# A change to a kernel

A Trainium2 kernel in raw Bass. Each change is traced through the code before it is run; then its result is given, and at the end why.

## The inputs

The reference program's inputs, by name, type and shape:

~~~text
x: float32 [8, 128, 512]
ctx_4096: float32 [8, 128, 512]
mask_1x1xSxS2_bk0: bool [1, 1, 128, 128]
mask_Bx1x4096_ff1: float32 [8, 1, 512]
g_xattn: float32 [2]
g_ffn: float32 [2]
L0_xattn_Wq: float32 [512, 4096]
L0_xattn_Wk: float32 [512, 1024]
L0_xattn_Wv: float32 [512, 1024]
L0_xattn_Wo: float32 [4096, 512]
L0_ffn_W_base: float32 [512, 512]
L0_ffn_b_base: float32 [512]
L0_ffn_lora_A: float32 [16, 8, 512]
L0_ffn_lora_B: float32 [16, 512, 8]
L0_ffn_router_W: float32 [16, 512]
L0_ffn_router_b: float32 [16]
L0_ffn_domain_prior: float32 [16]
L0_ffn_active: int32 [4]
L1_xattn_Wq: float32 [64, 128]
L1_xattn_bq: float32 [64]
L1_xattn_Wk: float32 [64, 128]
L1_xattn_bk: float32 [64]
L1_xattn_Wv: float32 [64, 128]
L1_xattn_bv: float32 [64]
L1_xattn_Wo: float32 [128, 64]
L1_xattn_bo: float32 [128]
L1_ffn_W_gate: float32 [512, 8]
L1_ffn_b_gate: float32 [8]
L1_ffn_W_e: float32 [8, 512, 512]
L1_ffn_b_e: float32 [8, 512]
~~~

## The kernel

This version passes the check below. Parts that the changes do not touch are left out, as marked.

~~~python
from contextlib import ExitStack
import concourse.bass as bass
from concourse import mybir
F32 = mybir.dt.float32
F32R = mybir.dt.float32r
U8 = mybir.dt.uint8
I32 = mybir.dt.int32
U32 = mybir.dt.uint32
ALU = mybir.AluOpType
ACT = mybir.ActivationFunctionType
AX = mybir.AxisListType
P = 128
B = 8
D = 512
KT = D // P
N = B * P
# ... lines 17 to 28 left out
EX = 8
TOP = 2
NT = (TOP * N + EX * (P - 1)) // P
NC = NT + 1
FIRST = 2
VN = PATCH * VA
CREDIT = 4
INV_SQRT_DH = float(1.0 / DH**0.5)
# ... lines 37 to 39 left out
def flamingo_gated_two_layers(nc, x, ctx, ctx_t, mask_tq, mask_b, g_xattn, g_ffn, wq0, wk0, wv0, wo0,
# ... lines 41 to 43 left out
    with ExitStack() as stack:
# ... lines 45 to 50 left out
        def sb(name, shape, dt=F32):
            size = 4
            for n in shape[1:]:
                size *= n
            if dt is U8:
                size //= 4
            at = place[0]
            place[0] = at + (size + 31) // 32 * 32
            assert place[0] <= base + ARENA, (name, place[0] - base)
            return nc.alloc_sbuf_tensor_at(name, shape, dt, offset=at)
# ... lines 61 to 65 left out
        X = sb("X", [P, B, D])
# ... lines 67 to 72 left out
        ident = sb("ident", [P, P])
# ... lines 74 to 78 left out
        ones = sb("ones", [P, P])
# ... lines 80 to 90 left out
        active_i = sb("active_i", [P, 4], I32)
# ... lines 92 to 133 left out
        at_lo = sb("at_lo", [P, 2, G * P], F32R)
        rot_a = sb("rot_a", [P, 2, D])
        rot_b = sb("rot_b", [P, 2, D])
        end_2 = place[0]
        place[0] = at_1
        wb_raw = sb("wb_raw", [P, KT, D])
        wb_hi = sb("wb_hi", [P, KT, D], F32R)
        wb_lo = sb("wb_lo", [P, KT, D], F32R)
        ZR = P + ET
        ar_raw = sb("ar_raw", [P, KT, ZR])
        ar_hi = sb("ar_hi", [P, KT, ZR], F32R)
        ar_lo = sb("ar_lo", [P, KT, ZR], F32R)
        lb = sb("lb", [P, D])
        bb = sb("bb", [P, D])
        bbg = sb("bbg", [P, D])
        ht_hi = sb("ht_hi", [P, 2, D], F32R)
        ht_lo = sb("ht_lo", [P, 2, D], F32R)
        t_b = sb("t_b", [P, 2, D])
        z_w = sb("z_w", [P, 2, P])
        z_wt = sb("z_wt", [P, 2, P])
        lg = sb("lg", [P, 2, ET])
        lg_max = sb("lg_max", [P, 2])
        lg_e = sb("lg_e", [P, 2, ET])
        lg_n = sb("lg_n", [P, 2, ET])
        lg_sum = sb("lg_sum", [P, 2])
        lg_inv = sb("lg_inv", [P, 2])
        alpha = sb("alpha", [P, 2, ET])
        assert place[0] <= at_2
        place[0] = at_1
        w_raw = [sb(f"w_raw{e}", [P, KT, D]) for e in range(EX)]
        place[0] = at_1
        y_in = over("y_in", [P, B, TOP, D])
        w_lo = sb("w_lo", [P, EX, KT, D], F32R)
        at_w_hi = place[0]
        w_hi = sb("w_hi", [P, EX, KT, D], F32R)
        r_d = sb("r_d", [P, 3, D])
        at_h2 = place[0]
        h2 = sb("h2", [P, 2, D])
        gl = sb("gl", [P, B, EX])
        rank_a = sb("rank_a", [P, B, EX, EX])
        rank_b = sb("rank_b", [P, B, EX, EX])
        rank = sb("rank", [P, B, EX])
        sel = sb("sel", [P, B, EX], F32R)
        route = sb("route", [P, P + NC + 1 + B * TOP + 2 * NC])
        tri_raw = over("tri_raw", [P, P])
        tri = sb("tri", [P, P], F32R)
        ones_r = sb("ones_r", [P, P], F32R)
        t_e = sb("t_e", [P, EX])
        t_before = sb("t_before", [P, EX])
        t_upto = sb("t_upto", [P, EX])
        real = sb("real", [P, TOP, NC])
        real_f = sb("real_f", [P, TOP, 3])
        real_i = sb("real_i", [P, TOP * 3], I32)
# ... lines 187 to 194 stand in the diff
        second = sb("second", [P, NC])
        padding = sb("padding", [P, NC])
        upto = sb("upto", [P, NC])
        gather_i = sb("gather_i", [P, NC], U32)
        scatter_i = sb("scatter_i", [P, NC], U32)
        iota_lo, bounds = route[:, 0:P], route[:, P:P + NC + 1]
        entry = route[:, P + NC + 1:P + NC + 1 + B * TOP]
        spare = route[:, P + NC + 1 + B * TOP:P + 2 * NC + 1 + B * TOP]
        tile_no = route[:, P + 2 * NC + 1 + B * TOP:P + 3 * NC + 1 + B * TOP]
        place[0] = at_h
        gx_hi = sb("gx_hi", [P, 2, KT, P], F32R)
        place[0] = at_h2
        gx_lo = sb("gx_lo", [P, 2, KT, P], F32R)
        place[0] = at_xt
        rows_in = sb("rows_in", [P, 3, D])
        hot = sb("hot", [P, B * TOP, P], F32R)
        tile_hot = sb("tile_hot", [P, B * TOP, NC], F32R)
        be_b = sb("be_b", [P, EX, D])
        assert place[0] <= at_xt + 8 * KT * N
        place[0] = at_xt + 4 * KT * N
        h3 = sb("h3", [P, 4, D])
        assert place[0] <= at_xt + 8 * KT * N
        place[0] = at_1 + 24 * KT * D + 7680
        q3 = sb("q3", [P, 2, 2, D], F32R)
        assert place[0] <= at_w_hi
        place[0] = at_w_hi + 8 * KT * D
        k3 = sb("k3", [P, 2, D], F32R)
        qk_hi = sb("qk_hi", [P, D], F32R)
        keep = sb("keep", [P, 2, D])
        mask_8 = over("mask_8", [B, D])
        p_w = sb("p_w", [P, 2, D])
        v_pad = sb("v_pad", [P, 2 * H1 * VN + E1 + H1])
        assert place[0] >= at_w_hi + 24 * KT * D
        mask_bb = sb("mask_bb", [P, B, D])
        ctx_s = sb("ctx_s", [P, 2, D])
        assert place[0] <= at_h2
        place[0] = at_h2
        pen = sb("pen", [B, PATCH, HG, P])
        qk_raw = sb("qk_raw", [P, D])
        qk_lo = sb("qk_lo", [P, D], F32R)
        place[0] = at_1 + 8 * KT * D
        o_t = sb("o_t", [P, B, D])
        s_max = sb("s_max", [P, 2, 4])
        s_sub = sb("s_sub", [P, 2, D])
        p_t = sb("p_t", [P, 2, D])
        o_inv = sb("o_inv", [P, 2, PATCH * H1])
        o_n = sb("o_n", [P, 2, PATCH * E1])
        assert place[0] <= at_1 + 24 * KT * D
        place[0] = at_xt
        k_blk = sb("k_blk", [P, 2, 2, PATCH, HG, P], F32R)
        assert place[0] <= at_xt + 8 * KT * N
        ps = stack.enter_context(nc.psum_tensor("ps", [P, 8, 512], F32))
        h_rows = nc.dram_tensor("h_rows", (1 + N, D), F32).ap()
        y_rows = nc.dram_tensor("y_rows", (TOP * N + NC * P, D), F32).ap()
# ... lines 249 to 273 left out
        s2_mm, mx_ok, sb_ok, p_ok = sem("s2_mm"), sem("mx_ok"), sem("sb_ok"), sem("p_ok")
# ... lines 275 to 279 left out
        wel_v, rank_mm, slot_ok, hot_ok, list_mm = (sem("wel_v"), sem("rank_mm"), sem("slot_ok"), sem("hot_ok"),
                                                           sem("list_mm"))
# ... lines 282 to 306 left out
        def bcast(t, n):
            return t.unsqueeze(1).to_broadcast([t.shape[0], n, t.shape[-1]])
# ... lines 309 to 313 left out
        def _(sp):
# ... lines 315 to 323 left out
            def load_x(k):
                sp.dma_start(X[:, 2 * k:2 * k + 2, :], x[2 * k:2 * k + 2].rearrange("b t d -> t b d")).then_inc(x_in[k], 16)
# ... lines 326 to 423 left out
            yv = y_rows[0:TOP * N].rearrange("(k b p) d -> p b k d", k=TOP, b=B)
            def tiles_up_to(n):
                few = (n + 1) * N // P
                return [sp.value_load(real_i[0:1, 3 * n + j:3 * n + j + 1], min_val=16 * ((few - j + 2) // 3), max_val=16 * ((NT - j + 2) // 3))
                        for j in range(3)]
            sp.wait_ge(real_ok, CREDIT + TOP + 2)
# ... lines 430 to 438 left out
            for b in range(B):
                sp.wait_ge(x4_ok, CREDIT + b + 1)
                sp.dma_start(out[b], X[:, b, :]).then_inc(out_done, 16)
            for j in range(3):
                sp.wait_ge(y_out[j], 16 * ((NT - j + 2) // 3))
            sp.wait_ge(out_done, 16 * B)
        @block.gpsimd
        def _(gp):
# ... lines 447 to 450 left out
            nc.gpsimd.memset(ones[:, :], 1.0).then_inc(ones_ok, 1)
            nc.gpsimd.memset(v_ones[:, :, :, :], 1.0).then_inc(ones_ok, 1)
            gp.wait_ge(ones_ok, CREDIT + 3)
            def row_scale(n, b, j):
                gp.wait_ge(aggr_ok, CREDIT + B * n + b + 1)
                nc.gpsimd.tensor_tensor(var_eps[:, j:j + 1], mean_var[:, j, 1:2], ln_eps[:, :], ALU.add).then_inc(eps_ok, 1)
# ... lines 457 to 473 left out
            def rope_sum(g, r):
# ... lines 475 to 480 left out
                nc.gpsimd.tensor_tensor(dst, rot_a[:, r % 2, :], rot_b[:, r % 2, :], ALU.add).then_inc(rope_ok, 1)
# ... lines 482 to 524 left out
            def mixed(b, j):
                gp.wait_ge(tb_ok, CREDIT + b + 1)
                nc.gpsimd.tensor_tensor(X[:, b, :], X[:, b, :], t_b[:, j, :], ALU.add).then_inc(x2_ok, 1)
# ... lines 528 to 530 left out
            def keys(b, first=0, end=H1):
                for u in range(first, end):
# ... lines 533 to 537 left out
                    nc.gpsimd.tensor_tensor(k_blk[0:PARTS, b % 2, g, patch, :, :], bcast(k3[0:PARTS, g, patch * P:(patch + 1) * P].bitcast(F32), HG),
                                            diag[0:PARTS, 0:HG].unsqueeze(2).to_broadcast([PARTS, HG, P]), ALU.mult).then_inc(kb_ok, 1)
# ... lines 540 to 570 left out
            def masked(b):
                gp.wait_ge(gelu_ok, CREDIT + b + 1)
                nc.gpsimd.tensor_tensor(o_t[0:E1, b, :], o_t[0:E1, b, :], mask_bb[0:E1, b, :], ALU.mult).then_inc(om_ok, 1)
# ... lines 574 to 597 left out
            for i in range(NT):
                if i + 4 < NT:
# ... lines 600 to 604 left out
        def _(ac):
            small = [
                (ident[:, :], c_ident), (cos[:, :], c_cos), (sin[:, :], c_sin), (mask8[:, :], mask_tq),
# ... lines 608 to 671 left out
            def group(g, p, odd, last=False, first=False):
                for k in range(G):
                    wo_split(g, k)
                if not odd and not first:
# ... lines 676 to 712 left out
            group(0, 0, False, first=True)
# ... lines 714 to 726 left out
            def zeros(b):
# ... lines 728 to 730 left out
                for n in range(2 * b, min(2 * b + 2, PADS)):
                    part = v_pad[:, n * size:(n + 1) * size].rearrange("p (c n) -> p c n", n=size // 5)
                    nc.scalar.activation(part, bcast(ident[:, 0:size // 5], 5), ACT.Copy, scale=0.0).then_inc(va_ok, 1)
# ... lines 734 to 759 left out
            def batch(b, j, first=False, more=True):
                for u in range(H1):
# ... lines 762 to 766 left out
                    elif not first:
# ... lines 768 to 770 left out
                    if u == 5 and not first:
# ... lines 772 to 774 left out
            batch(0, 0, first=True)
# ... lines 776 to 807 left out
            def relu(i):
# ... lines 809 to 811 left out
                nc.scalar.activation(r_d[:, i % 3, :], ps[:, 4 + i % 4, :], ACT.Relu, scale=1.0 / TOP).then_inc(r_ok, 1)
            rows_hi(0)
            for i in range(NT):
                if i + 1 < NT:
# ... lines 816 to 818 left out
        def _(ve):
# ... lines 820 to 823 left out
            def row_stats(n, b, j, ready, before=0):
                ve.wait_ge(ready, 16 if n == 0 else CREDIT + before + b + 1)
                nc.vector.bn_stats(stats[:, j, :], X[:, b, :]).then_inc(stat_ok, 1)
# ... lines 827 to 829 left out
            def normalise(b, j, done, rows=h):
                nc.vector.tensor_scalar(rows[:, j, :], X[:, b, :], mean[:, bass.ds(b, 1)], rstd[:, bass.ds(b, 1)],
                                        ALU.subtract, ALU.mult).then_inc(done, 1)
# ... lines 833 to 847 left out
            nc.vector.tensor_scalar(prior_e[:, :], prior_b[:, :], 1e-12, None, ALU.add).then_inc(prep_v, 1)
# ... lines 849 to 854 left out
            def rotate(g, r):
# ... lines 856 to 861 left out
                nc.vector.tensor_tensor(heads(rot_a[:, r % 2, :]), heads(bank), bcast(cos[:, :], 4), ALU.mult)
                nc.vector.tensor_tensor(heads(rot_b[0:64, r % 2, :]), heads(bank[64:128, :]), bcast(sin[64:128, :], 4), ALU.mult)
                nc.vector.tensor_tensor(heads(rot_b[64:128, r % 2, :]), heads(bank[0:64, :]), bcast(sin[0:64, :], 4),
                                        ALU.mult).then_inc(rot_ok, 1)
# ... lines 866 to 892 left out
            nc.vector.tensor_scalar(cap[:, :], ps[:, 7, 0:P], 0.5, TINY, ALU.is_lt, ALU.mult).then_inc(prep_v, 1)
            ve.wait_ge(prep_v, CREDIT + step)
            nc.vector.scalar_tensor_tensor(cap[:, :], maskf[:, :], BIG, cap[:, :], ALU.mult, ALU.add).then_inc(cap_ok, 1)
# ... lines 896 to 903 left out
            def mixed(b, j):
                ve.wait_ge(y_mm, CREDIT + b + 1)
                ve.wait_ge(x2_ok, CREDIT + b - 1)
                nc.vector.scalar_tensor_tensor(t_b[:, j, :], ps[:, 4 + j, :], tanh_g[:, 2:3], bbg[:, :], ALU.mult, ALU.add).then_inc(tb_ok, 1)
            def mix(b, j, first=False, last=False):
                ve.wait_ge(z_mm, CREDIT + b + 1)
                nc.vector.tensor_tensor(lg[:, j, :], ps[:, 2 + j, P:ZR], route_bias[:, :], ALU.add).then_inc(lg_ok, 1)
                ve.wait_ge(lg_ok, CREDIT + b + 1)
                nc.vector.tensor_reduce(lg_max[:, j:j + 1], lg[:, j, :], AX.X, ALU.max, negate=True).then_inc(lgm_ok, 1)
# ... lines 913 to 916 left out
                if not last and not first:
                    mix_lo(b + 1, 1 - j)
                ve.wait_ge(lge_ok, CREDIT + b + 1)
                nc.vector.tensor_tensor_reduce(out=lg_n[:, j, :], in0=lg_e[:, j, :], in1=count[:, 4, :], scale=1.0, scalar=0.0,
                                               op0=ALU.mult, op1=ALU.add, accum_out=lg_sum[:, j:j + 1]).then_inc(lgs_ok, 1)
# ... lines 922 to 924 left out
                nc.vector.tensor_scalar(alpha[:, j, :], lg_n[:, j, :], lg_inv[:, j:j + 1], 2.0, ALU.mult, ALU.mult).then_inc(al2_ok, 1)
                ve.wait_ge(al2_ok, CREDIT + b + 1)
                nc.vector.tensor_tensor(z_w[:, j, :].rearrange("p (e r) -> p e r", e=ET),
                                        ps[:, 2 + j, 0:P].rearrange("p (e r) -> p e r", e=ET),
                                        alpha[:, j, :].unsqueeze(2).to_broadcast([P, ET, RANK]), ALU.mult).then_inc(zw_ok, 1)
                if not first:
                    mixed(b - 1, 1 - j)
            def group(g, last=False):
                def mask(b):
                    ve.wait_ge(ex_ok, CREDIT + B * g + b + 1)
                    ve.wait_ge(pv_mm, CREDIT + B * g + b - 1)
                    nc.vector.tensor_tensor(heads(e_w[:, b % 2, :]), heads(ps[:, 2 + b % 2, :]), bcast(cap[:, :], G),
                                            ALU.min).then_inc(e_ok, 1)
                def scale(b):
# ... lines 939 to 944 left out
                    nc.vector.tensor_tensor(attn[:, b % 2, :].rearrange("p (a c n) -> p a c n", a=2, c=2), o[:, :, :, 0:P],
                                            inv.unsqueeze(3).to_broadcast([P, 2, 2, P]), ALU.mult).then_inc(at_ok, 1)
# ... lines 947 to 951 left out
                def add(b):
                    ve.wait_ge(wo_mm, CREDIT + B * g + b + 1)
                    nc.vector.tensor_tensor(X[:, b, :], ps[:, 7, :], X[:, b, :], ALU.add).then_inc(x1_ok, 1)
# ... lines 955 to 965 left out
                for b in range(1, B):
# ... lines 967 to 971 left out
                    add(b - 1)
# ... lines 973 to 978 left out
                else:
                    mix(0, 0, first=True)
                add(B - 1)
# ... lines 982 to 984 left out
            for k in range(4):
                nc.vector.scalar_tensor_tensor(count[:, k + 1, :], iota[:, :], active_f[:, k:k + 1], count[:, k, :],
                                               ALU.is_equal, ALU.add).then_inc(prep_v, 1)
                ve.wait_ge(prep_v, CREDIT + step + k + 1)
            step += 4
            nc.vector.tensor_scalar(absent[:, :], count[:, 4, :], 0.5, BIG, ALU.is_gt, ALU.mult).then_inc(prep_v, 1)
            ve.wait_ge(gates_ok, CREDIT + 1)
            nc.vector.tensor_tensor(route_1[:, :], log_prior[:, :], rb[:, :], ALU.add).then_inc(prep_v, 1)
            ve.wait_ge(prep_v, CREDIT + step + 2)
            nc.vector.tensor_scalar(absent2[:, :], absent[:, :], -BIG, None, ALU.add).then_inc(prep_v, 1)
            ve.wait_ge(prep_v, CREDIT + step + 3)
            nc.vector.tensor_tensor(route_bias[:, :], route_1[:, :], absent2[:, :], ALU.add).then_inc(prep_v, 1)
# ... lines 997 to 999 left out
            nc.vector.tensor_scalar(bbg[:, :], bb[:, :], tanh_g[:, 2:3], None, ALU.mult).then_inc(bbg_ok, 1)
# ... lines 1001 to 1007 left out
            def evict(b, j, bank=0):
# ... lines 1009 to 1011 left out
                nc.vector.scalar_tensor_tensor(qk_raw[:, :], ps[:, bank, :], bqk[:, 0:1], keep[:, j, :], ALU.add, ALU.mult).then_inc(qk_ev, 1)
            def values(b, j):
                ve.wait_ge(vc_mm, CREDIT + b + 1)
                blocks = v_pad[:, j * H1 * VN:j * H1 * VN + H1 * (VN + DH)].rearrange("p (n c) -> p n c", c=VN + DH)
                nc.vector.tensor_tensor(blocks[:, :, 0:VN].rearrange("p n (a w) -> p n a w", w=VA)[:, :, :, 0:DH],
                                        ps[:, 1, 0:PATCH * E1].rearrange("p (a h d) -> p h a d", a=PATCH, h=H1),
                                        bv1_b[:, :].rearrange("p (h d) -> p h d", h=H1).unsqueeze(2).to_broadcast([P, H1, PATCH, DH]),
                                        ALU.add).then_inc(cv_ok, 1)
            def row_max(b, u):
                ve.wait_ge(s2_mm, CREDIT + 8 * b + u + 1)
                nc.vector.tensor_reduce(s_max[:, u % 2, :], heads(ps[:, 2 + u % 2, :]), AX.X, ALU.max).then_inc(mx_ok, 1)
# ... lines 1023 to 1027 left out
            def over_sums(b, j):
# ... lines 1029 to 1032 left out
                nc.vector.tensor_tensor(o_n[:, j, :].rearrange("p (a h d) -> p a h d", a=PATCH, h=H1),
                                        o[:, :, 0:E1].rearrange("p a (h d) -> p a h d", h=H1),
                                        o_inv[:, j, :].rearrange("p (a h) -> p a h", a=PATCH).unsqueeze(3).to_broadcast([P, PATCH, H1, DH]),
                                        ALU.mult).then_inc(on_ok, 1)
            def batch(b, j, first=False, more=True, last=False):
                for u in range(H1):
                    row_max(b, u)
                    less_max(b, u)
                    if u == 0 and more and not first:
# ... lines 1042 to 1045 left out
                    if u == 3 and not first:
# ... lines 1047 to 1055 left out
            for b in range(2, B):
# ... lines 1057 to 1059 left out
                if b == 2:
                    ve.wait_ge(pen_raw, 16)
                    nc.vector.tensor_scalar(mask_8[:, :], mask_8[:, :], 0.0, MASKED, ALU.is_gt, ALU.mult).then_inc(pen_ok, 1)
                    ve.wait_ge(pen_ok, CREDIT + 2)
                    nc.vector.tensor_scalar(pen[:, :, :, :], mask_8[:, :].rearrange("b (a k) -> b a k", a=PATCH).unsqueeze(2).to_broadcast([B, PATCH, HG, P]),
                                            -MASKED, None, ALU.add).then_inc(pen_ok, 1)
                if b == B - 2:
                    nc.vector.memset(wo1g[E1:P, :], 0.0).then_inc(wo1_ok, 1)
                    ve.wait_ge(wo1_ok, CREDIT + 1)
                    nc.vector.tensor_scalar(wo1g[0:E1 + 1, :], wo1[:, :], tanh_g[0:E1 + 1, 1:2], None, ALU.mult).then_inc(wo1_ok, 1)
# ... lines 1070 to 1084 left out
            batch(0, 0, first=True)
            for b in range(1, B):
                batch(b, b % 2, more=b + 2 < B, last=b == B - 1)
            def masked(b):
                ve.wait_ge(gelu_ok, CREDIT + b + 1)
                nc.vector.tensor_tensor(o_t[0:E1, b, :], o_t[0:E1, b, :], mask_bb[0:E1, b, :], ALU.mult).then_inc(keep_ok, 1)
# ... lines 1091 to 1093 left out
            def attended(b, j):
                ve.wait_ge(c2_mm, CREDIT + b + 1)
                nc.vector.tensor_tensor(X[:, b, :], ps[:, OUT_BANK[b], :], X[:, b, :], ALU.add).then_inc(x3_ok, 1)
                row_stats(3, b, j, x3_ok)
            def final_rows(b, j):
                ve.wait_ge(rstd_ok, CREDIT + B * 3 + b + 1)
                nc.vector.tensor_scalar(final_row(b), X[:, b, :], mean[:, b:b + 1], rstd[:, b:b + 1],
                                        ALU.subtract, ALU.mult).then_inc(h_ok, 1)
            def expert_lo(n):
                ve.wait_ge(weh_ok, hi_count(n))
                e, k = divmod(n, KT)
                nc.vector.tensor_tensor(w_lo[:, e, k, :], w_raw[e][:, k, :], w_hi[:, e, k, :].bitcast(F32), ALU.subtract).then_inc(wel_v, 1)
            attended(0, 0)
            for b in range(1, B):
                attended(b, b % 2)
                final_rows(b - 1, 1 - b % 2)
            final_rows(B - 1, 1)
            def choose(half):
                at = slice(EARLY, B) if half else slice(0, EARLY)
                n = at.stop - at.start
                done = CREDIT + 6 * half
                ve.wait_ge(gate_mm, CREDIT + at.stop)
                nc.vector.tensor_tensor(gl[:, at, :], ps[:, 6 + half, 0:n * EX].rearrange("p (b e) -> p b e", b=n),
                                        bcast(bg[:, :], n), ALU.add).then_inc(rank_ok, 1)
                ve.wait_ge(rank_ok, done + 1)
                other = gl[:, at, :].unsqueeze(2).to_broadcast([P, n, EX, EX])
                mine = gl[:, at, :].unsqueeze(3).to_broadcast([P, n, EX, EX])
                nc.vector.tensor_tensor(rank_b[:, at, :, :], other, mine, ALU.is_equal).then_inc(rank_ok, 1)
                nc.vector.tensor_tensor(rank_a[:, at, :, :], other, mine, ALU.is_gt).then_inc(rank_ok, 1)
                ve.wait_ge(rank_ok, done + 2)
                nc.vector.tensor_tensor(rank_b[:, at, :, :], rank_b[:, at, :, :], lower[:, :, :].unsqueeze(1).to_broadcast([P, n, EX, EX]),
                                        ALU.mult).then_inc(rank_ok, 1)
                ve.wait_ge(rank_ok, done + 4)
                nc.vector.tensor_tensor(rank_a[:, at, :, :], rank_a[:, at, :, :], rank_b[:, at, :, :], ALU.add).then_inc(rank_ok, 1)
                ve.wait_ge(rank_ok, done + 5)
                nc.vector.tensor_reduce(rank[:, at, :], rank_a[:, at, :, :], AX.X, ALU.add).then_inc(rank_ok, 1)
                ve.wait_ge(rank_ok, done + 6)
                nc.vector.tensor_scalar(sel[:, at, :], rank[:, at, :], TOP - 0.5, None, ALU.is_lt).then_inc(sel_ok, 1)
            choose(0)
            choose(1)
            ve.wait_ge(rank_mm, CREDIT + 1)
            filled = rank_a[:, 0, :, :]
            nc.vector.tensor_tensor(filled, ps[:, 0, 0:EX].unsqueeze(2).to_broadcast([P, EX, EX]),
                                    bounds[:, 0:EX].unsqueeze(1).to_broadcast([P, EX, EX]), ALU.is_gt).then_inc(slot_ok, 1)
            ve.wait_ge(slot_ok, CREDIT + 1)
            nc.vector.tensor_reduce(t_e[:, :], filled, AX.X, ALU.add).then_inc(slot_ok, 1)
            ve.wait_ge(slot_ok, CREDIT + 2)
            earlier = rank_a[:, 1, :, :]
            nc.vector.tensor_tensor(earlier, lower[:, :, :], t_e[:, :].unsqueeze(1).to_broadcast([P, EX, EX]), ALU.mult).then_inc(slot_ok, 1)
            ve.wait_ge(slot_ok, CREDIT + 3)
            nc.vector.tensor_reduce(t_before[:, :], earlier, AX.X, ALU.add).then_inc(slot_ok, 1)
            ve.wait_ge(slot_ok, CREDIT + 4)
            ve.wait_ge(rank_mm, CREDIT + 2)
            nc.vector.scalar_tensor_tensor(slot[:, :, :], bcast(t_before[:, :], B), float(P),
                                           ps[:, 2, 0:64].rearrange("p (b e) -> p b e", b=B), ALU.mult, ALU.add).then_inc(slot_ok, 1)
            ve.wait_ge(slot_ok, CREDIT + 5)
            nc.vector.tensor_tensor(slot[:, :, :], slot[:, :, :], sel[:, :, :].bitcast(F32), ALU.mult).then_inc(slot_ok, 1)
            ve.wait_ge(slot_ok, CREDIT + 6)
            by_expert = slot2[:, :].rearrange("p (b k) -> p k b", b=B)
            nc.vector.tensor_reduce(both[:, :], slot[:, :, :], AX.X, ALU.add).then_inc(slot_ok, 1)
            nc.vector.tensor_reduce(by_expert[:, 1, :], slot[:, :, :], AX.X, ALU.max).then_inc(slot_ok, 1)
# ... lines 1155 to 1169 stand in the diff
                nc.vector.tensor_tensor(hot[:, at, :], bcast(iota_lo, KT), slot_lo[:, at].unsqueeze(2).to_broadcast([P, KT, P]),
                                        ALU.is_equal).then_inc(hot_ok, 1)
            at = slice(0, NT)
            ve.wait_ge(list_mm, CREDIT + 1)
            nc.vector.tensor_copy(upto[:, :], ps[:, 3, 128:128 + NC]).then_inc(slot_ok, 1)
            ve.wait_ge(slot_ok, CREDIT + 13)
            nc.vector.tensor_tensor(listed[:, at], upto[:, 0:NT], upto[:, 1:NC], ALU.subtract).then_inc(slot_ok, 1)
            ve.wait_ge(slot_ok, CREDIT + 14)
            nc.vector.tensor_scalar(second[:, at], listed[:, at], N + 0.5, -float(N), ALU.is_gt, ALU.mult).then_inc(slot_ok, 1)
            nc.vector.scalar_tensor_tensor(padding[:, at], listed[:, at], 0.5, spare[:, at], ALU.is_lt, ALU.mult).then_inc(slot_ok, 1)
            ve.wait_ge(slot_ok, CREDIT + 15)
            nc.vector.tensor_tensor(gather_i[:, at], second[:, at], listed[:, at], ALU.add).then_inc(slot_ok, 1)
            ve.wait_ge(slot_ok, CREDIT + 16)
            nc.vector.scalar_tensor_tensor(scatter_i[:, at], listed[:, at], -1.0, padding[:, at], ALU.add, ALU.add).then_inc(slot_ok, 1)
            nc.vector.tensor_tensor(t_upto[:, :], t_before[:, :], t_e[:, :], ALU.add).then_inc(slot_ok, 1)
            passed = rank_a[:, 2:5, :, :].rearrange("p b e f -> p (b e) f")
            ve.wait_ge(slot_ok, CREDIT + 19)
            nc.vector.tensor_tensor(passed, bcast(t_upto[:, :], NC), tile_no.unsqueeze(2).to_broadcast([P, NC, EX]), ALU.is_le).then_inc(slot_ok, 1)
            ve.wait_ge(slot_ok, CREDIT + 20)
            nc.vector.tensor_reduce(of_tile[:, :], passed, AX.X, ALU.add).then_inc(slot_ok, 1)
            ve.wait_ge(slot_ok, CREDIT + 21)
            nc.vector.tensor_scalar(of_tile_i[:, :], of_tile[:, :], EX - 1.0, None, ALU.min).then_inc(slot_ok, 1)
            for n in range(TOP):
                nc.vector.tensor_scalar(real[:, n, :], tile_no, t_upto[:, EX - TOP + n:EX - TOP + n + 1], 16.0, ALU.is_lt, ALU.mult).then_inc(real_ok, 1)
            ve.wait_ge(real_ok, CREDIT + TOP)
            nc.vector.tensor_reduce(real_f[:, :, :], real[:, :, :].rearrange("p k (n j) -> p k j n", j=3), AX.X, ALU.add).then_inc(real_ok, 1)
            ve.wait_ge(real_ok, CREDIT + TOP + 1)
            nc.vector.tensor_copy(real_i[:, :], real_f[:, :, :].rearrange("p k j -> p (k j)")).then_inc(real_ok, 1)
            ve.wait_ge(slot_ok, CREDIT + 22)
            ve.wait_ge(be_in, 16)
            def rows_lo(i):
                ve.wait_ge(gh_ok, CREDIT + i + 1)
                nc.vector.tensor_tensor(gx_lo[:, i % 2, :, :], heads(ps[:, i % 2, :]), gx_hi[:, i % 2, :, :].bitcast(F32),
                                        ALU.subtract).then_inc(glo_ok, 1)
            def biased(i):
                e = ve.value_load(of_tile_i[0:1, i:i + 1], min_val=0, max_val=EX - 1)
                ve.wait_ge(y2_mm, CREDIT + i + 1)
                bank = ps[:, 4 + i % 4, :]
                nc.vector.tensor_tensor(bank, bank, be_b[:, bass.ds(e, 1), :], ALU.add).then_inc(td_ok, 1)
            vector_lo = [*range(2 * KT, 4 * KT), *range(5 * KT - 1, 8 * KT, 2)]
            for n in vector_lo[:2]:
                expert_lo(n)
            rows_lo(0)
            for n in vector_lo[2:4]:
                expert_lo(n)
            for i in range(NT):
                if i + 1 < NT:
                    rows_lo(i + 1)
                biased(i)
                for n in vector_lo[4 + 2 * i:6 + 2 * i]:
                    expert_lo(n)
            for b in range(B):
                ve.wait_ge(yl_ok[b // 4], 32)
                nc.vector.scalar_tensor_tensor(X[:, b, :], y_in[:, b, 0, :], tanh_g[:, 3:4], X[:, b, :], ALU.mult, ALU.add).then_inc(y0_ok, 1)
            for b in range(B):
                ve.wait_ge(y_ok[b // 2], 32)
                ve.wait_ge(y0_ok, CREDIT + b + 1)
                nc.vector.scalar_tensor_tensor(X[:, b, :], y_in[:, b, 1, :], tanh_g[:, 3:4], X[:, b, :], ALU.mult, ALU.add).then_inc(x4_ok, 1)
        @block.tensor
        def _(pe):
# ... lines 1230 to 1238 left out
            def turn_rows(n, b, j, bank, rows=h):
                pe.wait_ge(h_ok, CREDIT + B * n + b + 1)
                pe.wait_ge(htl_ok, CREDIT + B * n + b - 1)
                for k in range(KT):
                    last = nc.tensor.transpose(ps[:, bank, k * P:(k + 1) * P], rows[:, j, k * P:(k + 1) * P], ident[:, :])
                last.then_inc(ht_mm, 1)
            def key_tile(g, half, first=0, end=KT):
                if half == 0 and first == 0:
                    pe.wait_ge(wkl_ok, CREDIT + g + 1)
                cols = slice(half * HALF, (half + 1) * HALF)
                last = product(ps[:, half, :], [(wk_hi[:, k, :], wk_lo[:, k, :], ct_hi[:, k, cols], ct_lo[:, k, cols])
                                                for k in range(first, end)], start=first == 0, stop=end == KT)
# ... lines 1251 to 1270 left out
            def keep_warm(n, stands, moves, bank):
                for _ in range(n):
                    nc.tensor.matmul(ps[:, bank, :], stands, moves, start=True, stop=True)
            pe.wait_ge(ones_ok, CREDIT + 3)
            keep_warm(3, ones[:, :], v_ones[:, 0:2, :, 0:P], 6)
# ... lines 1276 to 1283 left out
            nc.tensor.matmul(ps[:, 7, 0:P], ones[:, :], maskf[:, :], start=True, stop=True).then_inc(prep_mm, 1)
# ... lines 1285 to 1308 left out
            def group(g, p, odd, last=False, first=False):
                def query_tile(q):
# ... lines 1311 to 1314 left out
                    if first and head == 0:
# ... lines 1316 to 1318 left out
                    elif odd or first:
# ... lines 1320 to 1324 left out
                def next_keys(half, first=0, end=KT):
                    if not last:
                        if first == 0:
                            pe.wait_ge(rot_ok, CREDIT + 10 * g + 9 + half)
                        key_tile(g + 1, half, first, end)
# ... lines 1330 to 1343 left out
                def turn(b):
                    pe.wait_ge(at_ok, CREDIT + B * g + b + 1)
                    pe.wait_ge(al_ok, CREDIT + B * g + b)
                    for n in range(G):
                        last = nc.tensor.transpose(ps[:, 6, n * P:(n + 1) * P], attn[:, b % 2, n * P:(n + 1) * P], ident[:, :])
# ... lines 1349 to 1356 left out
                if not odd and not first:
# ... lines 1358 to 1360 left out
                if first:
# ... lines 1362 to 1365 left out
                if first:
# ... lines 1367 to 1394 left out
            group(0, 0, False, first=True)
# ... lines 1396 to 1402 left out
            def lora(b, j):
                pe.wait_ge(zw_ok, CREDIT + b + 1)
                pe.wait_ge(zt_ok, CREDIT + b)
                nc.tensor.transpose(ps[:, 6, 0:P], z_w[:, j, :], ident[:, :]).then_inc(zt_mm, 1)
            def lora_out(b, j):
                pe.wait_ge(zt_ok, CREDIT + b + 1)
                nc.tensor.matmul(ps[:, 4 + j, :], z_wt[:, j, :], lb[:, :], start=False, stop=True).then_inc(y_mm, 1)
            def mix(b, j, last=False):
                if not last:
                    turn_rows(1, b + 1, 1 - j, 1 - j)
                routed(b, j)
                lora(b - 1, 1 - j)
                based(b, j)
                lora_out(b - 1, 1 - j)
            def proj(b, j, rows, bank):
                pe.wait_ge(hc_ok, CREDIT + b + 1)
                nc.tensor.matmul(ps[:, bank, :], wqk1[:, :], rows[:, j, :], start=True, stop=True).then_inc(qk_mm, 1)
            for b in range(1, B):
                mix(b, b % 2, last=b == B - 1)
                if B - 4 <= b < B - 2:
                    pe.wait_ge(qk_ev, CREDIT + b - B + 4)
                    proj(b - B + 4, b % 2, p_w, 7)
            lora(B - 1, 1)
            lora_out(B - 1, 1)
            def context(b, j):
                pe.wait_ge(cv_ok, CREDIT + b)
                pe.wait_ge(ctxs_in[j], 8 * (b - j) + 16)
                for a in range(PATCH):
                    last = nc.tensor.matmul(ps[:, 1, a * E1:(a + 1) * E1], ctx_s[:, j, a * P:(a + 1) * P], wv1[:, :], start=True, stop=True)
                last.then_inc(vc_mm, 1)
            def scores(b, j, u):
                pe.wait_ge(kb_ok, CREDIT + H1 * b + u + 1)
                if u == 0:
                    pe.wait_ge(q3_in[j], 48 * (b - j) + 96)
                    pe.wait_ge(pen_in[j], 16 * (b - j) + 32)
                pe.wait_ge(sb_ok, CREDIT + 8 * b + u - 1)
                nc.tensor.matmul(ps[:, 2 + u % 2, :], q3[0:PARTS + 1, j, u % 2, (u // 2) * P:(u // 2 + 1) * P],
                                 k_blk[0:PARTS + 1, j, u % 2, u // 2, :, :], start=True, stop=True).then_inc(s2_mm, 1)
            def turn(b, u):
                pe.wait_ge(p_ok, CREDIT + 8 * b + u + 1)
                pe.wait_ge(pt_ok, CREDIT + 8 * b + u - 1)
                for n in range(4):
                    last = nc.tensor.transpose(ps[:, 4 + u % 2, n * P:(n + 1) * P], p_w[:, u % 2, n * P:(n + 1) * P], ident[:, :])
                last.then_inc(pt_mm, 1)
            def weighted(b, j, u):
                patch, grp = divmod(u, 2)
                if u == 0:
                    pe.wait_ge(cv_ok, CREDIT + b + 1)
                    pe.wait_ge(ot_ev, CREDIT + b - 1)
                pe.wait_ge(pt_ok, CREDIT + 8 * b + u + 1)
                for n in range(4):
                    head = 4 * grp + n
                    at = j * H1 * VN + head * VN + patch * VA
                    last = nc.tensor.matmul(ps[:, 6 + j, patch * VA:(patch + 1) * VA], p_t[:, u % 2, n * P:(n + 1) * P], v_pad[:, at:at + VA],
                                            start=head == 0, stop=head == H1 - 1)
                last.then_inc(pv2_mm, 1)
            def turn_out(b, j):
                pe.wait_ge(on_ok, CREDIT + b + 1)
                for a in range(PATCH):
                    last = nc.tensor.transpose(ps[0:E1, 6 + j, a * P:(a + 1) * P], o_n[:, j, a * E1:(a + 1) * E1], ident[:, :])
# ... lines 1463 to 1468 stand in the diff
                        scores(b + 1, 1 - j, u + 2 - H1)
                    if more and u == 1 and not first:
                        pe.wait_ge(qk_ev, CREDIT + b + 2)
                        proj(b + 2, j, h, 0)
                    if not last and u == 3 and not first:
                        context(b + 1, 1 - j)
                    if u >= 1:
                        turn(b, u - 1)
                    elif not first:
                        turn(b - 1, H1 - 1)
                    if u >= 2:
                        weighted(b, j, u - 2)
                    elif not first:
                        weighted(b - 1, 1 - j, H1 - 2 + u)
                    if u == 4 and not first:
                        turn_out(b - 1, 1 - j)
            context(0, 0)
            scores(0, 0, 0)
            scores(0, 0, 1)
            pe.wait_ge(qk_ev, CREDIT + 2)
            proj(2, 0, h, 0)
            context(1, 1)
            batch(0, 0, first=True)
            for b in range(1, B):
                batch(b, b % 2, more=b + 2 < B, last=b == B - 1)
            turn(B - 1, H1 - 1)
            weighted(B - 1, 1, H1 - 2)
            keep_warm(1, ident[:, :], X[:, 0, :], 2)
            weighted(B - 1, 1, H1 - 1)
            def output(b, j):
                if b < BY_VECTOR:
                    pe.wait_ge(keep_ok, CREDIT + B + b + 1)
                else:
                    pe.wait_ge(om_ok, CREDIT + b - BY_VECTOR + 1)
                if b == 2:
                    pe.wait_ge(ot_ev, CREDIT + B - 1)
                elif b == 3:
                    pe.wait_ge(gelu_ok, CREDIT + B)
                elif b >= 4:
                    pe.wait_ge(x3_ok, CREDIT + (b - 3 if b < 6 else b - 1))
                nc.tensor.matmul(ps[:, OUT_BANK[b], :], wo1g[:, :], o_t[:, b, :], start=True, stop=True).then_inc(c2_mm, 1)
            def turn_last(b):
                pe.wait_ge(h_ok, CREDIT + 2 * B + b + 1)
                pe.wait_ge(hth_ok, CREDIT + 2 * B + b - 1)
                for k in range(KT):
                    last = nc.tensor.transpose(ps[:, b % 2, k * P:(k + 1) * P], final_row(b)[:, k * P:(k + 1) * P], ident[:, :])
                last.then_inc(ht_mm, 1)
            def gate(b):
                pe.wait_ge(hth_ok, CREDIT + 2 * B + b + 1)
                for k in range(KT):
                    last = nc.tensor.matmul(ps[0:EX, 4 + b % 2, 0:P], wg[:, k, :], xt[:, k, b * P:(b + 1) * P],
                                            start=k == 0, stop=k == KT - 1)
                last.then_inc(ot_mm, 1)
            def gate_columns(b):
                pe.wait_ge(ot_ev, CREDIT + B - 1 + b + 1)
                nc.tensor.transpose(gate_bank(b), r_d[0:EX, 1 + b // 4, b % 4 * P:(b % 4 + 1) * P],
                                    ident[0:EX, 0:EX]).then_inc(gate_mm, 1)
            pe.wait_ge(wo1_ok, CREDIT + 2)
            pe.wait_ge(pen_raw, 32)
            output(0, 0)
            output(1, 1)
            turn_out(B - 1, 1)
# ... lines 1531 to 1536 stand in the diff
                if b >= 1:
                    gate(b - 1)
                if b >= 2:
                    gate_columns(b - 2)
            gate(B - 1)
            gate_columns(B - 2)
            gate_columns(B - 1)
            def chosen(b):
                return nc.tensor.matmul(ps[:, 0, 0:EX], ones_r[:, :], sel[:, b, :], start=b == 0, stop=b == B - 1)
            pe.wait_ge(kz_ok, CREDIT + 1)
            pe.wait_ge(tri_ok, CREDIT + 1)
            pe.wait_ge(sel_ok, CREDIT + 1)
            for b in range(EARLY):
                chosen(b)
            keep_warm(1, ident[:, :], X[:, 0, :], 5)
            pe.wait_ge(sel_ok, CREDIT + 2)
            for b in range(EARLY, B):
                last = chosen(b)
            last.then_inc(rank_mm, 1)
            nc.tensor.matmul(ps[:, 2, 0:64], tri[:, :], sel[:, :, :], start=True, stop=False)
# ... lines 1557 to 1563 stand in the diff
                last = nc.tensor.matmul(ps[:, 3, 128:128 + NC], hot[:, n, :], tile_hot[:, n, :], start=n == 0, stop=n == B * TOP - 1)
            last.then_inc(list_mm, 1)
            def turn_in(i):
                pe.wait_ge(rows_ok[i % 3], 16 * (i // 3) + 16)
                pe.wait_ge(glo_ok, CREDIT + i - 1)
                for k in range(KT):
                    last = nc.tensor.transpose(ps[:, i % 2, k * P:(k + 1) * P], rows_in[:, i % 3, k * P:(k + 1) * P], ident[:, :])
                last.then_inc(tr_mm, 1)
            def parts_done(i):
                if i < 2:
                    return 0, 2 * KT
                if i < 4:
# ... lines 1576 to 1582 stand in the diff
                pe.wait_ge(gh_ok, CREDIT + i + 1)
# ... lines 1584 to 1589 stand in the diff
                if i < EX:
                    by_v, by_p = parts_done(i)
                    pe.wait_ge(wel_ok, CREDIT + by_p)
                    if by_v:
                        pe.wait_ge(wel_v, CREDIT + by_v)
                for k in range(KT):
# ... lines 1596 to 1606 stand in the diff
    import numpy as np
    inv_freq = np.float32(1.0) / np.float32(10000.0) ** (np.arange(0, P, 2, dtype=np.float32) / np.float32(P))
    phase = np.arange(P, dtype=np.float32)[None, :] * np.tile(inv_freq, 2)[:, None]
    sin = np.sin(phase)
    sin[P // 2:] *= -1.0
    row = np.arange(P)
    diag = np.zeros((P, HG + 1), np.float32)
    diag[:, :HG] = (row[:, None] // DH) % HG == np.arange(HG)[None, :]
    diag[:, HG] = row < E1
# ... lines 1616 to 1622 stand in the diff
        "route": route, "ident": np.eye(P, dtype=np.float32), "cos": np.cos(phase).astype(np.float32), "sin": sin.astype(np.float32),
        "diag": diag, "iota": np.broadcast_to(np.arange(ET, dtype=np.float32), (P, ET)), "lower": lower,
    }
def kernel(x, ctx_4096, mask_1x1xSxS2_bk0, mask_Bx1x4096_ff1, g_xattn, g_ffn, L0_xattn_Wq, L0_xattn_Wk, L0_xattn_Wv,
           L0_xattn_Wo, L0_ffn_W_base, L0_ffn_b_base, L0_ffn_lora_A, L0_ffn_lora_B, L0_ffn_router_W, L0_ffn_router_b,
           L0_ffn_domain_prior, L0_ffn_active, L1_xattn_Wq, L1_xattn_bq, L1_xattn_Wk, L1_xattn_bk, L1_xattn_Wv,
           L1_xattn_bv, L1_xattn_Wo, L1_xattn_bo, L1_ffn_W_gate, L1_ffn_b_gate, L1_ffn_W_e, L1_ffn_b_e):
    import concourse.bacc as bacc
    import numpy as np
    from concourse.bass_utils import run_bass_kernel_spmd
    c = _constants()
    arrays = [
        ("x", x), ("ctx", ctx_4096), ("ctx_t", np.asarray(ctx_4096).reshape(N, D).T),
        ("mask_tq", np.asarray(mask_1x1xSxS2_bk0)[0, 0].T), ("mask_b", mask_Bx1x4096_ff1),
        ("g_xattn", g_xattn), ("g_ffn", g_ffn), ("wq0", L0_xattn_Wq), ("wk0", L0_xattn_Wk), ("wv0", L0_xattn_Wv),
        ("wo0", L0_xattn_Wo), ("wbase_t", np.asarray(L0_ffn_W_base).T), ("bbase", L0_ffn_b_base),
        ("lora_a_t", np.asarray(L0_ffn_lora_A).reshape(ET * RANK, D).T),
        ("lora_b", np.asarray(L0_ffn_lora_B).transpose(0, 2, 1).reshape(ET * RANK, D)),
        ("router_t", np.asarray(L0_ffn_router_W).T), ("router_b", L0_ffn_router_b), ("prior", L0_ffn_domain_prior),
        ("active", L0_ffn_active),
        ("wqk1t", np.concatenate([np.asarray(L1_xattn_Wq).T, np.asarray(L1_xattn_Wk).T], axis=1)),
        ("bqk1", np.concatenate([np.asarray(L1_xattn_bq), np.asarray(L1_xattn_bk)])[:, None]),
        ("wv1t", np.asarray(L1_xattn_Wv).T), ("bv1", L1_xattn_bv), ("wo1t", np.asarray(L1_xattn_Wo).T), ("bo1", L1_xattn_bo),
        ("wgate", L1_ffn_W_gate), ("bgate", L1_ffn_b_gate), ("we", L1_ffn_W_e), ("be", L1_ffn_b_e),
        ("c_ident", c["ident"]), ("c_cos", c["cos"]), ("c_sin", c["sin"]), ("c_diag", c["diag"]), ("c_iota", c["iota"]),
        ("c_lower", c["lower"]), ("c_route", c["route"]),
    ]
    nc = bacc.Bacc("TRN2", target_bir_lowering=False, num_devices=1)
    feed, args = {}, []
    for name, a in arrays:
        a = np.ascontiguousarray(a)
        feed["in_" + name] = a
        args.append(nc.dram_tensor("in_" + name, a.shape, mybir.dt.from_np(a.dtype), kind="ExternalInput").ap())
    args.append(nc.dram_tensor("out_x", (B, P, D), F32, kind="ExternalOutput").ap())
    flamingo_gated_two_layers(nc, *args)
    return run_bass_kernel_spmd(nc, [feed], core_ids=[0]).results[0]["out_x"]
~~~

## The check

Each version is built for the chip and then run in the instruction-level simulator with its race detector on. The run must end, and the outputs must be finite and agree with the reference within bounds. A version can fail by a data race, a semaphore race, a deadlock, NaN or inf, wrong values, a read of memory that it has not written, or a refusal by the build. The simulator fills memory that was never written with NaN and refuses most reads of bytes that still belong to an earlier tile.

## Change 1, to the kernel above

~~~diff
--- before.py
+++ after.py
@@ -187,8 +187,8 @@
         slot = sb("slot", [P, B, EX])
         slot2 = sb("slot2", [P, B * TOP])
         both = sb("both", [P, B])
-        above = sb("above", [P, B * TOP])
-        slot_lo = sb("slot_lo", [P, B * TOP])
+        slot_i = sb("slot_i", [P, B * TOP], I32)
+        slot_lo = sb("slot_lo", [P, B * TOP], I32)
         of_tile = sb("of_tile", [P, NC])
         of_tile_i = sb("of_tile_i", [P, NC], I32)
         listed = sb("listed", [P, NC])
@@ -1155,15 +1155,15 @@
             ve.wait_ge(slot_ok, CREDIT + 8)
             nc.vector.tensor_tensor(by_expert[:, 0, :], both[:, :], by_expert[:, 1, :], ALU.subtract).then_inc(slot_ok, 1)
             ve.wait_ge(slot_ok, CREDIT + 9)
+            nc.vector.tensor_copy(slot_i[:, :], slot2[:, :]).then_inc(slot_ok, 1)
             reached = r_d[:, 2, 0:B * TOP * NC].rearrange("p (n r) -> p n r", n=B * TOP)
             nc.vector.tensor_tensor(reached, slot2[:, :].unsqueeze(2).to_broadcast([P, B * TOP, NC]), bcast(bounds[:, 0:NC], B * TOP),
                                     ALU.is_ge).then_inc(slot_ok, 1)
             ve.wait_ge(slot_ok, CREDIT + 10)
-            nc.vector.tensor_reduce(above[:, :], reached, AX.X, ALU.add).then_inc(slot_ok, 1)
+            nc.vector.tensor_scalar(slot_lo[:, :], slot_i[:, :], P - 1, None, ALU.bitwise_and).then_inc(slot_ok, 1)
+            ve.wait_ge(slot_ok, CREDIT + 11)
             nc.vector.tensor_tensor(tile_hot[:, :, :], reached, entry.unsqueeze(2).to_broadcast([P, B * TOP, NC]),
                                     ALU.mult).then_inc(hot_ok, 1)
-            ve.wait_ge(slot_ok, CREDIT + 11)
-            nc.vector.scalar_tensor_tensor(slot_lo[:, :], above[:, :], -float(P), slot2[:, :], ALU.mult, ALU.add).then_inc(slot_ok, 1)
             ve.wait_ge(slot_ok, CREDIT + 12)
             for n in range(KT):
                 at = slice(n * KT, (n + 1) * KT)
@@ -1463,6 +1463,8 @@
                 last.then_inc(ot_mm, 1)
             def batch(b, j, first=False, more=True, last=False):
                 for u in range(H1):
+                    if first and u == 1:
+                        keep_warm(1, ident[:, :], bbg[:, :], 6)
                     if u + 2 < H1:
                         scores(b, j, u + 2)
                     elif not last:
@@ -1531,6 +1533,8 @@
             output(2, 0)
             output(3, 1)
             for b in range(B):
+                if b < 2:
+                    keep_warm(1, ident[:, :], bbg[:, :], b)
                 turn_last(b)
                 if b + 4 < B:
                     output(b + 4, b % 2)
@@ -1557,7 +1561,7 @@
             for b in range(1, B):
                 last = nc.tensor.matmul(ps[:, 2, b * EX:64], ones_r[:, :], sel[:, 0:B - b, :], start=False, stop=b == B - 1)
             last.then_inc(rank_mm, 1)
-            keep_warm(5, ident[:, :], X[:, 0, :], 5)
+            keep_warm(2, ident[:, :], X[:, 0, :], 5)
             for n in range(B * TOP):
                 if n % KT == 0:
                     pe.wait_ge(hot_ok, CREDIT + n // KT + 2)
@@ -1576,7 +1580,10 @@
                     return (i - 1) * KT, 2 * KT
                 return 2 * KT + (1, 3, 5, 7)[i - 4], 2 * KT + (3, 5, 7, 9)[i - 4]
             def expert(i):
-                e = pe.value_load(of_tile_i[0:1, i:i + 1], min_val=0, max_val=EX - 1)
+                if i > 0:
+                    e = pe.value_load(of_tile_i[0:1, i:i + 1], min_val=0, max_val=EX - 1)
+                else:
+                    e = first_expert
                 bank = ps[:, 4 + i % 4, :]
                 if i < EX:
                     pe.wait_ge(weh_ok, max(hi_count(KT * own + KT - 1) for own in range(i + 1)))
@@ -1584,6 +1591,8 @@
                 pe.wait_ge(r_ok, CREDIT + i - 3)
                 for k in range(KT):
                     nc.tensor.matmul(bank, gx_hi[:, i % 2, k, :], w_hi[:, bass.ds(e, 1), k, :], start=k == 0, stop=False)
+                if i == 0:
+                    turn_in(1)
                 pe.wait_ge(glo_ok, CREDIT + i + 1)
                 for k in range(KT):
                     nc.tensor.matmul(bank, gx_lo[:, i % 2, k, :], w_hi[:, bass.ds(e, 1), k, :], start=False, stop=False)
@@ -1596,11 +1605,11 @@
                     last = nc.tensor.matmul(bank, gx_hi[:, i % 2, k, :], w_lo[:, bass.ds(e, 1), k, :], start=False, stop=k == KT - 1)
                 last.then_inc(y2_mm, 1)
             keep_warm(5, ident[:, :], X[:, 0, :], 5)
+            pe.wait_ge(slot_ok, CREDIT + 22)
+            first_expert = pe.value_load(of_tile_i[0:1, 0:1], min_val=0, max_val=EX - 1)
             turn_in(0)
-            keep_warm(1, ident[:, :], X[:, 0, :], 5)
-            pe.wait_ge(slot_ok, CREDIT + 22)
             for i in range(NT):
-                if i + 1 < NT:
+                if 0 < i < NT - 1:
                     turn_in(i + 1)
                 expert(i)
 def _constants():
@@ -1616,7 +1625,7 @@
     lower = np.broadcast_to(np.tril(np.ones((EX, EX), np.float32), -1), (P, EX, EX))
     tok = np.arange(B)[None, :, None] * P + np.arange(P)[:, None, None] + N * np.arange(TOP)[None, None, :] + 1
     route = np.concatenate([
-        np.triu(np.ones((P, P)), 1), np.broadcast_to(np.arange(P) - P, (P, P)), np.broadcast_to(P * np.arange(NC + 1) - (np.arange(NC + 1) == 0), (P, NC + 1)),
+        np.triu(np.ones((P, P)), 1), np.broadcast_to(np.arange(P), (P, P)), np.broadcast_to(P * np.arange(NC + 1) - (np.arange(NC + 1) == 0), (P, NC + 1)),
         tok.reshape(P, B * TOP), TOP * N + 1 + np.arange(P)[:, None] + P * np.arange(NC)[None, :],
         np.broadcast_to(np.arange(NC), (P, NC))], axis=1).astype(np.float32)
     return {
~~~

### Trace

1. The hunks in order.
- Allocation: `above` becomes `slot_i` (I32), and `slot_lo` becomes I32.
- Vector slots: a copy to `slot_i` and a `bitwise_and` to `slot_lo` replace the `above` reduction and the subtraction. This touches `slot_ok`, `hot_ok`, `reached` and `tile_hot`.
- `batch`: `keep_warm(1, ident, bbg, 6)` on the first batch at u=1.
- Final rows: `keep_warm(1, ident, bbg, b)` for b<2, in banks 0 and 1.
- Listing: keep_warm count 5 becomes 2, bank 5.
- `expert`: for i=0 the register is `first_expert`; `turn_in(1)` moves between the gx_hi and gx_lo products.
- Tail: the slot_ok wait and a value_load come before `turn_in(0)`; the loop guard becomes `0 < i < NT - 1`.
- Constants: iota_lo changes from p-128 to p.

2. Allocation. `slot_i` is 16 four-byte elements, 64 bytes, exactly what `above` took. No later address moves.

3. Slot arithmetic. The old code had bounds[0] = -1 and bounds[r] = 128r, so `above` = floor(slot/128)+1, and `slot_lo` was slot mod 128 - 128, matched against p-128. The new code has slot AND 127, matched against p. Slot 0 gives 0 against 0; slot 300 gives 44; slot 2943 gives 127. Slots are whole and non-negative (strict triangle counts plus 128 times a tile count), so the copy to I32 is exact. The Trainium skill's page on DVE scalar operands states that AND is exact on raw 32-bit lanes. The later is_equal takes an fp32 and an int32 input; integer streams are converted, and 0..127 is exact.

4. Does the count on `slot_ok` still hold? After the expert subtraction it is CREDIT+9.
- Old: reached 10, above 11, slot_lo 12.
- New: slot_i 10, reached 11, slot_lo 12.
- `slot_lo` waits for 10, which covers slot_i. `tile_hot` waits for 11, which covers reached. The hot loop waits for 12, which covers slot_lo.
- Then upto 13, listed 14, second 15, padding 16, gather 17, scatter 18, t_upto 19, passed 20, of_tile 21, of_tile_i 22.

All increments come from one in-order engine. `hot_ok` still gets tile_hot first, then four chunks. `reached` needs 16*24 = 384 columns of 512. This hunk closes.

5. First expert. `pe.wait_ge(slot_ok, CREDIT + 22)` stands just before `first_expert = pe.value_load(of_tile_i[0:1, 0:1]...`, and 22 is of_tile_i's own increment. The old wait stood before expert(0), so it is only earlier. Nothing on Vector up to 22 waits for `turn_in(0)`.

6. Does moving `turn_in(1)` lose or double a tile? NT = 3064//128 = 23.
- i=0: no turn in the loop; expert(0) turns tile 1.
- i=1: turns 2. i=11: turns 12. i=21: turns 22. i=22: none.

Each is turned once. `turn_in(1)` writes bank 1 while expert(0) accumulates in bank 4, so no zero region is shared. It waits for rows_ok[1], a gather, and glo_ok CREDIT+0. Vector runs `rows_lo(1)` before `biased(0)`, and PE reaches `turn_in(1)` without needing biased(0). No cycle appears in the printed lines.

7. The shorter keep_warm on bank 5 only drops dummy writes.

8. The first batch's keep_warm, PSUM side. Bank 6 last held the `lora(B - 1, 1)` transpose, and `lora_out` waits for `zt_ok, CREDIT + b + 1`, so it was evacuated. The first `weighted(0, ...)` writes bank 6 later on PE. No conflict on this side.

9. The moving operand. It is `bbg[:, :]`, written in layer 0, and placed in the at_1 region that layer 1 reuses. Do its bytes remain undisturbed at u=1? Bytes from at_1:
- wb_raw, wb_hi, wb_lo: 3*8192, to 24576.
- ar_raw, ar_hi, ar_lo: each 16*(128+ET); together 6144+48*ET when ET is even.
- lb and bb: 4096.
- bbg therefore starts at 34816+48*ET and is 2048 long.

ET is in a left-out line; `"p (e r) -> p e r", e=ET` over 128 columns makes it a divisor of 128. For ET=8, bbg is 35200 to 37248; for ET=4, 35008 to 37056; for ET=16, 35584 to 37632.

10. Layer 1 from `place[0] = at_1 + 8 * KT * D`, that is 16384:
- o_t: 16384 bytes, to 32768.
- s_max: 32 bytes, to 32800.
- s_sub[0]: to 34848.
- s_sub[1]: 34848 to 36896.
- p_t: 36896 to 40992.

So s_sub[1] overlaps bbg for every ET up to 32; with ET=8 bytes 35200 to 36896 are shared, and the start of p_t also lies under bbg.

11. Is the write to s_sub[1] ordered after the PE read? Vector runs `row_max(0, 0)`, `less_max`, `row_max(0, 1)`, `less_max`. The body of `less_max` is left out; its place after row_max, with `sb_ok` gating the score bank's reuse, indicates that it writes s_sub[u % 2]. Before it, `row_max(0, 1)` waits for `s2_mm, CREDIT + 2`, the increment of `scores(0, 0, 1)`.

PE order is: scores 0, scores 1, proj(2), context(1), then u=0 `scores(0,0,2)` waiting for sb_ok CREDIT+1, then u=1 keep_warm, then `scores(0,0,3)` waiting for sb_ok CREDIT+2. Thus the keep_warm comes after the increment that releases the s_sub[1] write and before the wait that would follow it.

12. Could another edge order them? The keep_warm carries no increment. The first PE increment after it is s2_mm for scores 3, consumed by row_max(0, 3), later on Vector than less_max(0, 1). In the other direction, PE has waited only for sb_ok CREDIT+1, i.e. less_max(0, 0), not u=1. A left-out wait on an increment made after the keep_warm would hold u=1 behind scores 3, which itself needs sb_ok CREDIT+2; that could not progress. No printed edge joins the read and the write.

The p_t overlap is different: `turn(0, 0)` follows keep_warm on PE, and its pt_mm precedes the evacuation. The Trainium skill's TensorE page says matmuls complete in program order, so that part is ordered.

13. The other keep_warm at b<2 reads the same bytes later. There w_raw[4] covers 32768 to 40960, and expert loads reuse it. Their DMA waits are left out, as is OUT_BANK, so this place stays undecided. In the printed order the dummy precedes `turn_last`'s waits on h_ok and hth_ok.

14. Forecast. The slot rework, counts and tile turns hold. The fault met first is in the first attention batch of layer 1: TensorE reads bbg while VectorE may write s_sub[1] over the same bytes, with no semaphore between them. The result goes to a discarded bank, so values would not suffer, but the race detector should stop the run.

Verdict before the run: it fails with a data race (chance of passing: 10 in 100).

### Result

The version failed with a data race.

~~~text
RaceCondition: Single-core race (core 0)
WRITE(s_sub_199) without proper synchronization with prior op READ(bbg_124) which is PE instruction #2979, but this WRITE is only synchronized with PE instructions through #2972.
Prior Instruction I-7633 :  PE Matmult out=[dt.float32@ps_set+3072:[[4096, 128], [1, 512]]] in=[dt.float32@bbg_124_set:[[512, 128], [1, 512]], dt.float32@ident_54_set:[[128, 128], [1, 128]]] start_tensor_calc=True stop_tensor_calc=True tile_size=(128, 128) tile_position=(0, 0) 
Current Instruction I-3540 : DVE TensorTensor wait:S[p_ok]>=4 out=[dt.float32@s_sub_199_set+512:[[1024, 128], [1, 512]]] in=[dt.float32@ps_set+1536:[[4096, 128], [1, 512]], dt.float32@s_max_198_set+4:[[8, 128], [1, 4], [0, 128]]] op=AluOpType.subtract  update:S[sb_ok]++1
~~~

## Trying a fix

Steps 10 to 12 found it: PE #2979 is the warm-up reading `bbg` into `ps` +3072, bank 6; the DVE subtract writes `s_sub` +512, half 1, synchronized with PE only through #2972. Both warm-ups need operands outside reused space; step 13's shares the slip.

~~~diff
--- before.py
+++ after.py
@@ -1465,5 +1465,5 @@
                 for u in range(H1):
                     if first and u == 1:
-                        keep_warm(1, ident[:, :], bbg[:, :], 6)
+                        keep_warm(1, ident[:, :], X[:, 0, :], 6)
                     if u + 2 < H1:
                         scores(b, j, u + 2)
@@ -1535,5 +1535,5 @@
             for b in range(B):
                 if b < 2:
-                    keep_warm(1, ident[:, :], bbg[:, :], b)
+                    keep_warm(1, ident[:, :], X[:, 5, :], b)
                 turn_last(b)
                 if b + 4 < B:
~~~

Row 0 of X was mixed before `lora` passed its waits, and `attended(0, 0)` writes it only after `output(0, 0)`. The later dummies read row 5, since row 0 may then be changing; `output(5, 1)` follows both on PE. Counts and space stay. Left-out writers of X, or a fault in the integer slots or the early `turn_in(1)` hidden by the first stop, remain the risk, probably small. Chance of passing: 82 in 100.

The patched version passed the check.

The pass confirms that the race is gone; the patched version was not run on a chip. It cures the race, since row 0 of `X` keeps its bytes until after `output(0, 0)`, and gives up neither dummy nor adds a wait. The first try's "step 13's shares the slip" is a guess: the loads over `bbg` there are left out, and no run tested that hunk alone. The order after the last mix into row 5 also rests partly on left-out calls.

## Why change 1 failed

The rule comes from the message: a write over bytes that another engine read earlier needs a semaphore path from the read, or from an instruction ordered after it, to the write. Before the change the printed reads of `bbg` stood on VectorE, in the layer-0 `mixed`, ahead of the layer-1 writes, so the overlay needed no edge to PE.

On a chip the torn read would reach only bank 6, where `weighted` starts with `start=head == 0`; the skill's PSUM page says first_mm overwrites. The product is discarded, so only the checker objects (not run).

The trace in hindsight. The forecast was right, and steps 10 to 12 decided it: the byte overlap, then the missing edge between the dummy and the write.

Step 11 rested on the left-out body of `less_max`; the message confirms that it writes `s_sub` half 1 and raises `sb_ok`. Step 13 left the second place open: the failing run stops before settling it, and the patched version no longer reads `bbg` there either. The pass of the patched version, which differs only in the two `keep_warm` operands, also supports the closings in steps 3 to 6 and 8.

To carry over. When an added dummy matmul reads an operand from an earlier phase, compute that tile's byte range against the later overlays in the same arena, and if another engine writes the overlay, look for an increment on the read or on a later matmul or transpose that the writer waits on, directly or through another engine, even though the product is thrown away.
